# A change to a kernel

A Trainium2 kernel in Tile for eight cores. Each change is traced through the code before it is run; then its result is given, and at the end why.

## The inputs

From the reference program:

~~~python
kernel_name = 'mk_adaln_d1_jaxref_r8_2598e1'
~~~

The reference program's inputs, by name, type and shape, before any split over the cores:

~~~text
L0_attn_x: bfloat16 [16, 256, 256]
L0_attn_w0: bfloat16 [2, 128, 128]
L0_attn_w1: bfloat16 [2, 128, 128]
L0_attn_w2: bfloat16 [2, 128, 128]
L0_attn_W_qkv: bfloat16 [256, 768]
L0_attn_W_lr: bfloat16 [256, 6]
L0_attn_b_lr: bfloat16 [6]
L0_attn_W_proj: bfloat16 [256, 256]
L0_attn_onorm_w: bfloat16 [128]
L0_ffn_gate_w: bfloat16 [64, 256]
L0_ffn_w_gate: bfloat16 [64, 176, 256]
L0_ffn_w_up: bfloat16 [64, 176, 256]
L0_ffn_w_down: bfloat16 [64, 256, 176]
L0_ffn_sh_gate: bfloat16 [352, 256]
L0_ffn_sh_up: bfloat16 [352, 256]
L0_ffn_sh_down: bfloat16 [256, 352]
L0_c: bfloat16 [16, 256]
L0_wmod: bfloat16 [256, 1536]
~~~

## The kernel

This version passes the check below. Parts that the changes do not touch are left out, as marked.

~~~python
import concourse.bass as bass
from concourse import mybir
from concourse.libnrt import PhysicalAddress, get_dma_mask_from_physical, logical_to_physical_core_id
F32 = mybir.dt.float32
BF = mybir.dt.bfloat16
I32 = mybir.dt.int32
CUT = 32
NOV = 128 - CUT
ALU = mybir.AluOpType
ACT = mybir.ActivationFunctionType
AX = mybir.AxisListType
GROUPS = [list(range(8))]
NSA, NSB, NSC = 3.4375, -4.78125, 2.03125
LR0 = -4.600165843963623
KW, EW, DT, SW = 368, 992, 1984, 2240
MESH = ("core_a", "core_b", "hbm")
class Merge:
    def __init__(self):
        self.free, self.done, self.last, self.prev, self.slots = {}, {}, {}, {}, {}
    def tile(self, t, tag, bufs):
        h = self.slots.setdefault(tag, [])
        if len(h) >= bufs:
            self.prev[t.tensor.name] = h[-bufs]
        h.append(t.tensor.name)
    @staticmethod
    def cost(e, name, out, ins):
# ... lines 27 to 32 left out
        if e == "Activation":
# ... lines 34 to 40 left out
        out, ins = aps
# ... lines 42 to 49 left out
    def ready(self, x, eng):
# ... lines 51 to 56 left out
        return t + {"PE": 0.22, "Activation": 0.19, "Pool": 0.08}.get(e, 0.15)
    def put(self, op):
        fn, a, k = op
        eng, (out, ins), nm = fn
# ... lines 61 to 72 left out
def kernel(tc, ins, outs):
    nc = tc.nc
    V, S, G, T, Y = nc.vector, nc.scalar, nc.gpsimd, nc.tensor, nc.sync
# ... lines 76 to 80 left out
    C = ctx.enter_context(tc.sbuf_pool(name="const", bufs=1))
    def ct(shape, dt, name):
        return C.tile(shape, dt, name=name, tag=name)
    xt = ct([128, 4, 256], BF, "xt")
    cT = ct([128, 2, 2], BF, "cT")
    EV = ctx.enter_context(tc.sbuf_pool(name="every", bufs=2))
    wmod = EV.tile([128, 2, 1536], BF, name="wmod", tag="ev", bufs=2)
    actx = ExitStack()
    W = actx.enter_context(tc.sbuf_pool(name="stage", bufs=1))
    def at(shape, dt, name, bufs=1):
        return W.tile(shape, dt, name=name, tag=name, bufs=bufs)
# ... lines 92 to 101 left out
    S.dma_start(out=cT[:, :, 0], in_=ins["L0_c"][0].rearrange("(k p) -> p k", p=128), allow_slow_non_contiguous=True)
    S.dma_start(out=wmod[:, :, 0:512], in_=wmv[:, :, 0:512])
# ... lines 104 to 121 left out
    ENG = {id(V): "DVE", id(S): "Activation", id(G): "Pool", id(T): "PE"}
    TYP = {"DVE": mybir.EngineType.DVE, "Activation": mybir.EngineType.Activation, "Pool": mybir.EngineType.Pool, "PE": mybir.EngineType.PE}
    def OP(fn, *a, **k):
        if fn is mm or fn == T.transpose:
            return ("PE", (a[0], [a[1], a[2]]), "mm"), (fn, a), k
        name = fn.__name__
        ins = [k[q] for q in ("in_", "in0", "in1", "in_to_replace", "in_values", "scale", "scalar", "scalar1") if q in k and hasattr(k[q], "tensor")]
        out = k["out"] if "out" in k else a[0]
        if k.get("op") is ALU.pow:
            name = "pow"
        if name == "scalar_tensor_tensor":
            name = "stt"
        return (ENG[id(fn.__self__)], (out, ins), name), (fn, a), k
# ... lines 135 to 143 left out
    def merge(streams):
        live = [[g, pen, None, al] for g, pen, al in streams]
        while live:
            call = None
            with tc.manual_schedule(engines=set(TYP.values())):
                while live and call is None:
                    best = None
                    for st_ in list(live):
# ... lines 152 to 163 left out
                        if callable(st_[2]):
                            key = -1.0
                        else:
                            t0_, t1_ = MG.look(st_[2])
                            key = t0_ + st_[1] + (st_[3] * (t1_ - t0_) if len(st_) > 3 else 0.0)
                        if best is None or key < best[0]:
                            best = (key, st_)
# ... lines 171 to 186 left out
    G.affine_select(out=idb[:], in_=idb[:], compare_op=ALU.not_equal, fill=1.0, base=0, pattern=[[-1, 128]], channel_multiplier=1)
    ones = ct([128, 128], BF, "ones")
    G.memset(ones[:], 1.0)
# ... lines 190 to 196 left out
    iota = ct([128, 32], BF, "iota")
# ... lines 198 to 202 left out
        G.tensor_copy(out=bdof[:], in_=bdo[:])
        for j in range(3):
            V.tensor_scalar(out=aI[:, j * 128:j * 128 + 128], in0=idb[:], scalar1=NSA, scalar2=None, op0=ALU.mult)
        V.tensor_scalar(out=bI[:], in0=idb[:], scalar1=NSB, scalar2=None, op0=ALU.mult)
    def consts3():
        G.memset(mLT[:], 1.0)
        G.affine_select(out=mLT[:], in_=mLT[:], compare_op=ALU.is_gt, fill=0.0, base=0, pattern=[[1, 128]], channel_multiplier=-1)
        G.memset(mBL[:], 0.0)
        G.memset(mBL[0:64, 64:128], 1.0)
        G.tensor_tensor(out=mLE[:], in0=bdo[:], in1=mBL[:], op=ALU.add)
        G.iota(out=iota[:], pattern=[[1, 32]], base=0, channel_multiplier=0, allow_small_or_imprecise_dtypes=True)
# ... lines 214 to 223 left out
    sel = ct([128, 4, 64], BF, "sel")
    mx = ct([128, 4, 8], F32, "mx")
    K = actx.enter_context(tc.sbuf_pool(name="work", bufs=1))
    def wt(shape, dt, name, bufs=1):
        t = K.tile(shape, dt, name=name, tag=name, bufs=bufs)
# ... lines 229 to 232 left out
    def pp(shape, dt, name, tag, bufs=1):
        t = PS.tile(shape, dt, name=name, tag=tag, bufs=bufs)
# ... lines 235 to 238 left out
    def pS(shape, dt, name):
        return pp(shape, dt, name, "S")
    def pO_(shape, dt, name):
        return pp(shape, dt, name, "O")
    def pC(shape, dt, name, h=0):
        return pp(shape, dt, name, f"C{h}")
    def mm(o, l, r, start=True, stop=True):
        T.matmul(o, l, r, start=start, stop=stop, skip_group_check=True)
    with tc.high_priority(40000):
        cs = ct([128, 2, 2], F32, "cs")
        S.activation(out=cs[:], in_=cT[:], func=ACT.Sigmoid)
        cf = ct([128, 2, 2], F32, "cf")
        V.tensor_tensor(out=cf[:], in0=cs[:], in1=cT[:], op=ALU.mult)
        chl = [ct([128, 2, 2], BF, "chi"), ct([128, 2, 2], BF, "clo")]
        V.tensor_copy(out=chl[0][:], in_=cf[:])
        V.tensor_tensor(out=chl[1][:], in0=cf[:], in1=chl[0][:], op=ALU.subtract)
# ... lines 255 to 258 left out
    def modmm(j):
        pm = (pS if j == 0 else pO_)([128, 512], F32, "pm")
# ... lines 261 to 263 left out
        yield OP(S.copy, out=modb[:, 2 * j:2 * j + 2, :].rearrange("p a b -> p (a b)"), in_=pm[:])
    with tc.high_priority(40000):
        run(modmm(0))
        V.tensor_scalar(out=modb[:, 1], in0=modb[:, 1], scalar1=1.0, scalar2=None, op0=ALU.add)
    def modclamp():
        yield OP(V.tensor_scalar, out=modb[:, 4], in0=modb[:, 4], scalar1=1.0, scalar2=None, op0=ALU.add)
        sgn = wt([128, 256], F32, "t0")
        for j in (2, 5):
            yield OP(V.tensor_scalar, out=sgn[:], in0=modb[:, j], scalar1=0.0, scalar2=2.0, op0=ALU.is_ge, op1=ALU.mult)
            yield OP(V.scalar_tensor_tensor, out=modb[:, j], in0=modb[:, j], scalar=-1.0, in1=modb[:, j], op0=ALU.mult, op1=ALU.max)
            yield OP(V.tensor_scalar, out=modb[:, j], in0=modb[:, j], scalar1=0.25, scalar2=None, op0=ALU.max)
            yield OP(V.scalar_tensor_tensor, out=modb[:, j], in0=sgn[:], scalar=-1.0, in1=modb[:, j], op0=ALU.add, op1=ALU.mult)
    def layernorm(src, sh, sc, out_ap, tag, lo=None, E=None):
        st = wt([128, 6], F32, "st", 2)
        yield OP(V.bn_stats, out=st[:], in_=src)
        mv = wt([128, 2], F32, "mv", 2)
        yield OP(V.bn_aggr, out=mv[:], in_=st[:])
        ve = wt([128, 1], F32, "ve", 2)
        yield OP(V.tensor_scalar, out=ve[:], in0=mv[:, 1:2], scalar1=1e-5, scalar2=None, op0=ALU.add)
        rs = wt([128, 1], F32, "rs", 2)
        yield OP(G.tensor_tensor, out=rs[:], in0=ve[:], in1=mhalf[:, 0:1], op=ALU.pow)
        z = wt([128, 256], F32, "z", 2)
        yield OP(V.tensor_scalar, out=z[:], in0=src, scalar1=mv[:, 0:1], scalar2=rs[:, 0:1], op0=ALU.subtract, op1=ALU.mult)
        if lo is None:
            yield OP(V.tensor_tensor, out=z[:], in0=z[:], in1=modb[:, sc], op=ALU.mult)
            yield OP(V.tensor_tensor, out=out_ap, in0=z[:], in1=modb[:, sh], op=ALU.add)
        else:
            yield OP(E.tensor_tensor, out=z[:], in0=z[:], in1=modb[:, sc], op=ALU.mult)
            yield OP(E.tensor_tensor, out=z[:], in0=z[:], in1=modb[:, sh], op=ALU.add)
            yield OP(S.copy, out=out_ap, in_=z[:])
            yield OP(E.tensor_tensor, out=lo, in0=z[:], in1=out_ap, op=ALU.subtract)
    R = [wt([128, 2, 3, 128], BF, f"R{h}", bufs=3) for h in range(2)]
    pw = pS([128, 2, 128], BF, "pw")
    for h in range(2):
        T.transpose(pw[:, h], wn[1][:, h, :], idb[:])
    for h in range(2):
        for b in range(2):
            S.copy(out=R[h][:, b, 0], in_=wn[0][:, h])
            S.copy(out=R[h][:, b, 1], in_=wn[2][:, h])
# ... lines 303 to 307 left out
    for k in range(2):
        S.copy(out=wl2[:, k, :, 0:2], in_=wv[:, k, :, 0:3:2])
        S.copy(out=wl2[:, k, :, 2:3], in_=wv[:, k, :, 1:2])
    G.tensor_scalar(out=bl2[:, :, 0:2], in0=bv[:, :, 0:3:2], scalar1=LR0, scalar2=None, op0=ALU.add)
    G.tensor_scalar(out=bl2[:, :, 2:3], in0=bv[:, :, 1:2], scalar1=LR0, scalar2=None, op0=ALU.add)
    h1T = at([128, 2, 512], BF, "h1T")
    def stageA():
        st = K.tile([128, 4, 6], F32, name="st4", tag="st4", bufs=1)
        mv = K.tile([128, 4, 2], F32, name="mv4", tag="mv4", bufs=1)
        for ci in range(4):
            V.bn_stats(out=st[:, ci], in_=xt[:, ci])
        for ci in range(4):
            V.bn_aggr(out=mv[:, ci], in_=st[:, ci])
        ve = wt([128, 4], F32, "ve4")
        V.tensor_scalar(out=ve[:], in0=mv[:, :, 1], scalar1=1e-5, scalar2=None, op0=ALU.add)
        rs = wt([128, 4], F32, "rs4")
        G.tensor_tensor(out=rs[:], in0=ve[:], in1=mhalf[:, 0:4], op=ALU.pow)
        pl = pO_([128, 4, 6], F32, "pl")
        for ci in range(4):
# ... lines 327 to 329 left out
            V.scalar_tensor_tensor(out=h1[:], in0=z[:], scalar=rs[:, ci:ci + 1], in1=modb[:, 0], op0=ALU.mult, op1=ALU.add)
# ... lines 331 to 333 left out
            S.copy(out=h1T[:, :, 128 * ci:128 * ci + 128], in_=pt[:])
            for k in range(2):
                mm(pl[:, ci], h1T[:, k, 128 * ci:128 * ci + 128], wl2[:, k].rearrange("p h i -> p (h i)"), start=(k == 0), stop=(k == 1))
        V.tensor_tensor(out=lr[:].rearrange("p c h i -> p c (h i)"), in0=pl[:], in1=bl2[:].rearrange("p h i -> p (h i)").unsqueeze(1).to_broadcast([128, 4, 6]), op=ALU.add)
        lrf = lr[:].rearrange("p a b c -> p (a b c)")
        S.activation(out=lrf, in_=lrf, func=ACT.Softplus)
# ... lines 340 to 342 left out
    def stageB(ci):
# ... lines 344 to 349 left out
        for a, b in ((0, 4), (4, 6)):
            pq = pS([128, b - a, 128], F32, f"pq{a}")
# ... lines 352 to 356 left out
        yield OP(G.tensor_tensor, out=sq[:], in0=sg[:, 0:4], in1=sg[:, 0:4], op=ALU.mult)
        n = wt([128, 4], F32, "qn", 2)
        yield OP(V.reduce_sum, out=n[:], in_=sq[:], axis=AX.X)
        yield OP(G.tensor_tensor, out=n[:], in0=n[:], in1=half[:, 0:4], op=ALU.pow)
        yield OP(V.tensor_scalar, out=n[:], in0=n[:], scalar1=1e-5, scalar2=None, op0=ALU.add)
        yield OP(V.reciprocal, out=n[:], in_=n[:])
        yield OP(V.tensor_tensor, out=qk[:, 0:4], in0=sg[:, 0:4], in1=n[:].unsqueeze(2).to_broadcast([128, 4, 128]), op=ALU.mult)
        pt = pS([128, 6, 128], BF, "pt6")
        for j in range(6):
            yield OP(T.transpose, pt[:, j], qk[:, j], idb[:])
        yield OP(S.copy, out=qkvT[ci][:], in_=pt[:])
        pg = pS([128, 4, 128], F32, "pgs")
        for j in range(4):
            yield OP(mm, pg[:, j], qkvT[ci][:, 2 + j], qkvT[ci][:, 2 + j])
        for b in range(2):
            sl = slice(64 * b, 64 * b + 64)
            yield OP(S.copy, out=Kst[ci][sl, :, 0:2, sl], in_=pg[sl, 0:2, sl].unsqueeze(2).to_broadcast([64, 2, 2, 64]))
            yield OP(S.copy, out=Kst[ci][sl, :, 2, sl], in_=pg[sl, 2:4, sl])
    def stageB2(ci):
        for h in range(2):
# ... lines 377 to 379 left out
            pll = pS([128, 3, 128], F32, "pll")
# ... lines 381 to 390 left out
    V.tensor_scalar(out=wp[:], in0=wp[:], scalar1=onw[:, 0:1], scalar2=None, op0=ALU.mult)
    consts3()
    def norms(h, Rt, scl):
        sq = wt([128, 2, 3, 128], BF, f"sqn{h}")
        yield OP(V.tensor_tensor, out=sq[:], in0=Rt[:], in1=Rt[:], op=ALU.mult)
        pn = pC([128, 4], F32, "pn", h)
        for i in range(2):
            for b in range(2):
                yield OP(mm, pn[:, 2 * i + b:2 * i + b + 1], sq[:, b, i, :], ones[:, 0:1])
        n6 = wt([128, 6], F32, f"nn6{h}")
        yield OP(V.reduce_sum, out=n6[:, 4:6], in_=sq[:, :, 2], axis=AX.X)
# ... lines 402 to 406 left out
        yield OP(G.tensor_tensor, out=n6b[:], in0=n6[:], in1=half[:, 0:6], op=ALU.pow)
# ... lines 408 to 412 left out
        yield OP(V.tensor_scalar, out=w0n[:, h], in0=n6[:], scalar1=1e-30, scalar2=None, op0=ALU.max)
        yield OP(V.reciprocal, out=iw0n[:, h], in_=w0n[:, h])
# ... lines 415 to 418 left out
    def cp(dst, src, sc=None):
        if sc is None:
            yield OP(S.copy, out=dst, in_=src)
# ... lines 422 to 429 left out
    def step(ci, h, R, sig, pg):
# ... lines 431 to 449 left out
        yield OP(V.tensor_tensor, out=dhh[:], in0=pg[:, 2], in1=gh[:, 1], op=ALU.mult)
        sgm = wt([128, 128], BF, f"sgm{h}")
        yield OP(V.tensor_tensor, out=sgm[:], in0=gh[:, 0], in1=s[:], op=ALU.mult)
        T3 = wt([128, 3, 128], BF, f"T3{h}")
        u = wt([128, 128], BF, f"u{h}")
        yield OP(V.scalar_tensor_tensor, out=u[:], in0=s[:], scalar=-1.0, in1=sgm[:], op0=ALU.add, op1=ALU.mult)
        yield OP(V.tensor_tensor, out=T3[:, 1], in0=pg[:, 2], in1=sgm[:], op=ALU.mult)
        yield OP(V.tensor_tensor, out=u[:], in0=s[:], in1=u[:], op=ALU.subtract)
        yield OP(V.tensor_tensor, out=T3[:, 2], in0=sgm[:], in1=gh[:, 1], op=ALU.mult)
        yield OP(V.tensor_tensor, out=T3[:, 0], in0=dhh[:], in1=u[:], op=ALU.mult)
# ... lines 460 to 469 left out
        yield OP(V.tensor_tensor, out=Kd[:], in0=pGr[:], in1=LL[ci][:, h], op=ALU.mult)
        pr = wt([128, 3, 128], BF, f"pr{h}")
        yield OP(V.tensor_tensor, out=pr[:], in0=Kd[:], in1=Kst[ci][:, h], op=ALU.mult)
        ptr = pC([128, 8], F32, "ptr", h)
        for j in range(3):
            yield OP(mm, ptr[:, j:j + 1], pr[:, j], ones[:, 0:1])
        tr = wt([128, 3], F32, f"tr{h}")
        yield OP(V.tensor_copy, out=tr[:], in_=ptr[:, 0:3])
# ... lines 478 to 484 left out
        yield OP(V.tensor_scalar, out=n3[:], in0=ptr[:, 4:7], scalar1=0.0, scalar2=None, op0=ALU.max)
        n3b = wt([128, 3], F32, f"n3b{h}")
        yield OP(G.tensor_tensor, out=n3b[:], in0=n3[:], in1=half[:, 0:3], op=ALU.pow)
# ... lines 488 to 494 left out
        yield OP(V.tensor_scalar, out=n3b[:], in0=n3b[:], scalar1=1e-7, scalar2=None, op0=ALU.add)
        inv = wt([128, 3], F32, f"inv{h}")
        yield OP(V.reciprocal, out=inv[:], in_=n3b[:])
        i2 = wt([128, 3], F32, f"i2{h}")
        yield OP(V.tensor_tensor, out=i2[:], in0=inv[:], in1=inv[:], op=ALU.mult)
        MT = wt([128, 3, 128], BF, f"MT{h}")
        cM = wt([128, 3, 128], BF, f"cM{h}")
        yield OP(V.scalar_tensor_tensor, out=cM[:], in0=pM[:], scalar=NSC, in1=i2[:].unsqueeze(2).to_broadcast([128, 3, 128]), op0=ALU.mult, op1=ALU.mult)
# ... lines 503 to 531 left out
        def vfill(p, l):
            yield OP(mm, flat(p[:, 0:2]), l, flat(dn[:, 0:2]), start=True, stop=False)
            yield OP(mm, p[:, 2], l, qkn[ci][:, 4 + h], start=False, stop=False)
        Vv = [dn[:, 0], dn[:, 1], qkn[ci][:, 4 + h]]
        Uu = [qkn[ci][:, 2 + h], qkn[ci][:, 2 + h], dn[:, 2]]
        pW = pG("pW", h)
        yield from vfill(pW, bI[:])
        for j in range(3):
            yield OP(mm, pW[:, j], NT[:, j], Vv[j], start=False)
        W1 = wt([128, 3, 128], BF, f"cM{h}")
        yield from cp(W1[:], pW[:], 1.0 / NSC)
        pTV = pG("pTV", h)
        yield from vfill(pTV, aI[:, 0:128])
        pPU = pG("pPU", h)
        for j in range(3):
            yield OP(mm, pPU[:, j], Pm[:, j], Uu[j])
        PU = wt([128, 3, 128], BF, f"pr{h}")
        yield OP(V.tensor_tensor, out=PU[:], in0=pPU[:], in1=inv[:].unsqueeze(2).to_broadcast([128, 3, 128]), op=ALU.mult)
        for j in range(3):
            yield OP(mm, pTV[:, j], NT[:, j], W1[:, j], start=False)
        TV = wt([128, 3, 128], BF, f"MT{h}")
        yield from cp(TV[:], pTV[:])
        Rn = wt([128, 2, 3, 128], BF, f"R{h}", bufs=3)
        for b in range(2):
            pX = pG("pX", h)
            yield OP(mm, flat(pX[:, 0:2]), idb[:], flat(R[:, b, 0:2]), start=True, stop=False)
            yield OP(mm, pX[:, 2], idb[:], R[:, b, 2] if sig is None else R1s[:, b], start=False, stop=False)
            sl = slice(64 * b, 64 * b + 64)
            for j in range(3):
                l, r = (PU, TV) if j < 2 else (TV, PU)
                yield OP(mm, pX[:, j], l[sl, j], r[sl, j], start=False)
            if b == 0:
                yield OP(S.copy, out=Rn[:, b], in_=pX[:])
            else:
                yield OP(V.tensor_copy, out=Rn[:, b], in_=pX[:])
        pgn = None
        if ci < 3 and ("B", ci + 1) in flags:
            pgn = yield from gate(h, ci + 1, Rn)
        n6 = yield from norms(h, Rn, None if sig is None else sig["sq"][:])
        isn = wt([128, 6], F32, f"invs{h}", bufs=2)
        yield OP(V.scalar_tensor_tensor, out=isn[:], in0=n6[:], scalar=1e-5, in1=iw0n[:, h] if sig is None else sig["iw0s"][:], op0=ALU.add, op1=ALU.mult)
        sn = wt([128, 6], F32, f"sig{h}", bufs=4)
        yield OP(V.reciprocal, out=sn[:], in_=isn[:])
        nw = {"s": sn, "inv": isn}
        states[ci, h] = (Rn, nw)
        flags.add(("X", ci, h))
        if ci < 3:
            while ("B", ci + 1) not in flags:
                yield None
            if pgn is None:
                pgn = yield from gate(h, ci + 1, Rn)
        return Rn, nw, pgn
    posm = ct([128, 4, 64], BF, "posm")
    wq = ct([128, 4, 64], BF, "wq")
    def perm_out(ap):
        return ap.rearrange("t (p r i) -> t r p i", p=4, r=8)
    def nat_in(ap):
        return ap.rearrange("t (r p i) -> t r p i", r=8, p=4)
    def onehot(E, q, ci):
        return OP(E.tensor_tensor, out=Sgs[q][:, ci], in0=posm[:, ci, 8 * q:8 * q + 8].unsqueeze(2).to_broadcast([128, 8, 32]),
                  in1=iota[:].unsqueeze(1).to_broadcast([128, 8, 32]), op=ALU.is_equal)
    def counts():
        pc = pS([128, 64], F32, "pc")
# ... lines 595 to 600 stand in the diff
        gh = wt([128, 2, 2, 128], BF, "ogh")
        sT = wt([128, 2, 128], BF, "osT")
        po = pO_([128, 2, 2, 128], F32, "po")
        for h in range(2):
            for i in range(2):
                for b in range(2):
                    yield OP(mm, po[:, h, i, 64 * b:64 * b + 64], R[h][:, b, i], qkvT[ci][:, h, 64 * b:64 * b + 64])
        for h in range(2):
            yield OP(V.tensor_tensor, out=gh[:, h].rearrange("p i (b c) -> p (i b) c", b=2), in0=po[:, h].rearrange("p i (b c) -> p (i b) c", b=2),
                            in1=sig[h]["s"][:, 0:4].unsqueeze(2).to_broadcast([128, 4, 64]), op=ALU.mult)
        yield OP(S.activation, out=s[:], in_=gh[:, :, 0], func=ACT.Sigmoid)
        if ci == 3:
            flags.add("s3")
        yield OP(V.tensor_tensor, out=sT[:], in0=gh[:, :, 0], in1=gh[:, :, 1], op=ALU.mult)
        yield OP(V.tensor_tensor, out=sT[:], in0=sT[:], in1=s[:], op=ALU.mult)
        pw = pO_([128, 2, 2, 128], BF, "pw1")
        for b in range(2):
            for h in range(2):
                yield OP(T.transpose, pw[:, h, b], R[h][:, b, 2], idb[:])
        w1 = wt([128, 2, 2, 128], BF, "w1nat")
        yield OP(S.copy, out=w1[:], in_=pw[:])
        po2 = pO_([128, 2, 128], F32, "po2")
        for h in range(2):
            for b in range(2):
                yield OP(mm, po2[:, h, 64 * b:64 * b + 64], w1[:, h, b], sT[:, h, 64 * b:64 * b + 64])
        oT = wt([128, 2, 128], BF, "oT")
        for h in range(2):
            yield OP(V.tensor_tensor, out=oT[:, h].rearrange("p (b c) -> p b c", b=2), in0=po2[:, h].rearrange("p (b c) -> p b c", b=2),
                            in1=sig[h]["s"][:, 4:6].unsqueeze(2).to_broadcast([128, 2, 64]), op=ALU.mult)
        osq = wt([128, 2, 128], BF, "osq")
        yield OP(V.tensor_tensor, out=osq[:], in0=oT[:], in1=oT[:], op=ALU.mult)
        pms = pO_([128, 2], F32, "pms")
        for h in range(2):
            yield OP(mm, pms[:, h:h + 1], osq[:, h], ones[:, 0:1])
        rs = wt([128, 2], F32, "ors", 2)
        yield OP(V.tensor_scalar, out=rs[:], in0=pms[:], scalar1=1.0 / 128, scalar2=1e-5, op0=ALU.mult, op1=ALU.add)
        yield OP(G.tensor_tensor, out=rs[:], in0=rs[:], in1=mhalf[:, 0:2], op=ALU.pow)
        pa = pO_([128, 2, 256], F32, "pa")
        for h in range(2):
            yield OP(mm, pa[:, h], oT[:, h], wp[:, h, :])
        t0 = wt([128, 256], F32, "t0")
        yield OP(S.activation, out=t0[:], in_=pa[:, 0], func=ACT.Copy, scale=rs[:, 0:1])
        yield OP(V.scalar_tensor_tensor, out=t0[:], in0=pa[:, 1], scalar=rs[:, 1:2], in1=t0[:], op0=ALU.mult, op1=ALU.add)
        yield OP(E.tensor_tensor, out=t0[:], in0=t0[:], in1=modb[:, 2], op=ALU.mult)
        yield OP(E.tensor_tensor, out=x1[:, ci], in0=t0[:], in1=xt[:, ci], op=ALU.add)
        lo = wt([128, 256], BF, "h2lo")
        yield from layernorm(x1[:, ci], 3, 4, h2[:, ci], "l2", lo=lo[:], E=E)
        pt = pO_([128, 4, 128], BF, "pt4")
        for k in range(2):
            yield OP(T.transpose, pt[:, k], h2[:, ci, 128 * k:128 * k + 128], idb[:])
            yield OP(T.transpose, pt[:, 2 + k], lo[:, 128 * k:128 * k + 128], idb[:])
        yield OP(V.tensor_copy, out=h2T[:, :, 128 * ci:128 * ci + 128], in_=pt[:, 0:2])
        loT = wt([128, 2, 128], BF, "loT")
        yield OP(S.copy, out=loT[:], in_=pt[:, 2:4])
        pl = pO_([128, 64], F32, "plg")
        for k in range(2):
            yield OP(mm, pl[:], h2T[:, k, 128 * ci:128 * ci + 128], gwT[:, k, :], start=(k == 0), stop=False)
        for k in range(2):
            yield OP(mm, pl[:], loT[:, k, :], gwT[:, k, :], start=False, stop=(k == 1))
        yield OP(V.tensor_copy, out=lg[:, ci], in_=pl[:])
        yield OP(V.max, out=mx[:, ci], in_=lg[:, ci])
        if ci == 3:
            flags.add("lg3")
        m6 = wt([128, 8], F32, "m6", 2)
        yield OP(V.tensor_copy, out=m6[:, 0:6], in_=mx[:, ci, 0:6])
        yield OP(V.tensor_copy, out=m6[:, 6:7], in_=mx[:, ci, 0:1])
        yield OP(V.tensor_copy, out=m6[:, 7:8], in_=mx[:, ci, 0:1])
        rep = wt([128, 64], F32, "rep")
        yield OP(V.match_replace, out=rep[:], in_to_replace=m6[:], in_values=lg[:, ci], imm_value=-3.0e38)
        yield OP(V.tensor_tensor, out=sel[:, ci], in0=rep[:], in1=lg[:, ci], op=ALU.not_equal)
        ppo = pO_([128, 64], F32, "pp")
        yield OP(mm, ppo[:], mLT[:], sel[:, ci])
# ... lines 673 to 675 left out
        yield OP(V.scalar_tensor_tensor, out=posf[:], in0=ppo[:], scalar=1.0, in1=sel[:, ci], op0=ALU.add, op1=ALU.mult)
        yield OP(V.tensor_scalar, out=perm_out(posm[:, ci]), in0=nat_in(posf[:]), scalar1=-1.0, scalar2=None, op0=ALU.add)
    gwT = ct([128, 2, 64], BF, "gwT")
    pgw = pO_([128, 2, 64], BF, "pgw")
    for k in range(2):
        T.transpose(pgw[:, k], gwn[:, 128 * k:128 * k + 128], idb[0:64, 0:64])
    V.tensor_copy(out=gwT[:], in_=pgw[:])
# ... lines 683 to 699 left out
    def prep_pair(p, pp_):
        wgn, wun, wgt, wut, wdn = wl[p]
        stg = C.tile([128, SW], BF, name=f"stg{p}", tag="stg", bufs=4)
        yield OP(G.memset, stg[:, DT:DT + 256], 0.0)
        for i in range(2):
            for k in range(2):
                yield OP(G.memset, stg[:, EW * i + KW * k + 304:EW * i + KW * k + 320], 0.0)
        for i in range(2):
            e = i
            ea = stg[:, EW * i:EW * i + EW]
# ... lines 710 to 719 left out
            cpy = S.copy
# ... lines 721 to 726 left out
            yield OP(S.copy, out=stg[64 * i:64 * i + 48, DT:DT + 256], in_=pdt[64 * i:64 * i + 48, :])
        stgs[p] = stg
    stgs = {}
    def bcast(p, pool, tag, bufs):
        every[p] = pool.tile([128, 8, SW], BF, name=f"every{p}", tag=tag, bufs=bufs)
        with tc.collective(replica_groups=GROUPS, shared_outs=[every[p][:]], sems=1) as cc:
            (recv,) = cc.sems
            inc = cc.remote_dma_broadcast_einops(every[p][:], stgs[p][:], remote_sem=recv, repeat="R p f -> S p R f")
            cc.wait_inc(recv, inc, acquire=[every[p][:]])
    def prep_shared():
        for j in range(2):
            pe = pS([128, 704], BF, "psh")
# ... lines 739 to 743 left out
        pe = pS([128, 3, 256], BF, "pshd")
# ... lines 745 to 748 left out
        yield OP(V.tensor_copy, out=shdT[:, 0:2], in_=pe[:, 0:2])
        yield OP(V.tensor_copy, out=shdT[0:96, 2], in_=pe[0:96, 2])
    load_pair(0)
    load_pair(1)
    flags = set()
    states = {}
    lrow = ct([128, 8], F32, "lrow")
    V.tensor_copy(out=lrow[:], in_=ltab[:].rearrange("p a b -> p (a b)")[:, bass.ds(pid * 8, 8)])
    def chain(h):
        R_, sig = R[h], None
        pg = yield from gate(h, 0, R_)
        for ci in range(4):
            while ci == 3 and ("O", 0) not in flags:
                yield None
            R_, sig, pg = yield from step(ci, h, R_, sig, pg)
    def outs_():
        yield from modmm(1)
        yield from modmm(2)
        yield from modclamp()
        yield 0.24
        yield from prep_pair(0, pO_)
        yield lambda: (load_pair(2), bcast(0, EV, "ev", 2))
        for ci in range(4):
            while ("X", ci, 0) not in flags or ("X", ci, 1) not in flags:
                yield None
            yield 0.039
            yield from opath(ci, [states[ci, 0][0], states[ci, 1][0]], [states[ci, 0][1], states[ci, 1][1]])
            flags.add(("O", ci))
            if ci < 3:
                for q in range(2):
                    yield onehot(V, q, ci)
            yield 0.24
            if ci == 0:
                yield from prep_pair(1, pO_)
                yield lambda: (load_pair(3), bcast(1, EV, "ev", 2))
    def exps(cis):
        for ci in cis:
            yield OP(G.tensor_scalar, out=nmx[:, ci:ci + 1], in0=mx[:, ci, 0:1], scalar1=-1.0, scalar2=None, op0=ALU.mult)
            yield OP(S.activation, out=ex[:, ci], in_=lg[:, ci], func=ACT.Exp, bias=nmx[:, ci:ci + 1], accum_out=Z[:, ci:ci + 1])
    def feed():
        for ci in range(1, 4):
            while ci > 1 and (("X", ci - 2, 0) not in flags or ("X", ci - 2, 1) not in flags):
                yield None
            yield 0.1
            yield from stageB(ci)
            yield from stageB2(ci)
            flags.add(("B", ci))
        yield 0.24
        yield from prep_shared()
        yield from prep_pair(2, pS)
        while ("X", 3, 1) not in flags:
            yield None
        yield from prep_pair(3, pS)
        while ("O", 2) not in flags or "s3" not in flags:
            yield None
        yield from exps(range(3))
        while "lg3" not in flags:
            yield None
        yield from exps([3])
        yield OP(S.activation, out=warm[:], in_=Z[:, 3:4], func=ACT.Silu)
    nmx, Z, sm = (ct([128, 4], F32, n) for n in ("nmx", "Z", "sm"))
# ... lines 810 to 815 stand in the diff
    call = ct([128, 8, 64], F32, "call")
    with tc.collective(replica_groups=GROUPS, shared_outs=[call[:]], sems=1) as cc:
        (recv,) = cc.sems
        inc = cc.remote_dma_broadcast_einops(call[:], cnt[:], remote_sem=recv, repeat="R p f -> S p R f")
        cc.wait_inc(recv, inc, acquire=[call[:]])
    for q in range(2):
        issue(onehot(V, q, 3))
    gp = pS([128, 4, 64], F32, "gp")
    for ci in range(4):
        for cj in range(4):
            mm(gp[:, ci], (mLT if cj == ci else mLE if cj < ci else mBL)[:], sel[:, cj], start=(cj == 0), stop=(cj == 3))
    V.tensor_copy(out=gpos[:], in_=gp[:])
    pctx.close()
    actx.close()
    MP = ctx.enter_context(tc.sbuf_pool(name="moe", bufs=1, reuse_waits="tile"))
    def mt(shape, dt, name):
        return MP.tile(shape, dt, name=name, tag=name)
    def mw(shape, dt, name, bufs=2):
        return MP.tile(shape, dt, name=name, tag=name, bufs=bufs)
    bcast(2, MP, "ev2", 1)
    PM = ctx.enter_context(tc.psum_pool(name="psM", bufs=1, reuse_waits="tile"))
    y0 = PM.tile([128, 2, 256], F32, name="y0", tag="y0", bufs=1)
    y1 = PM.tile([128, 2, 256], F32, name="y1", tag="y1", bufs=1)
    yy = [y0, y1]
    def pB(shape, dt, name):
        return PM.tile(shape, dt, name=name, tag="B", bufs=6)
    hTt = [mt([128, 4, 128], BF, f"hTt{q}") for q in range(2)]
    base = ct([128, 64], F32, "base")
    for q in range(2):
        G.memset(hTt[q][:], 0.0)
    st = {}
    def softmax():
        G.tensor_tensor(out=ex[:], in0=ex[:], in1=sel[:], op=ALU.mult)
        V.reduce_sum(out=sm[:], in_=ex[:], axis=AX.X)
        V.scalar_tensor_tensor(out=sm[:], in0=Z[:], scalar=1e-20, in1=sm[:], op0=ALU.mult, op1=ALU.add)
        V.reciprocal(out=sm[:], in_=sm[:])
    def capacity():
        t8 = mt([128, 8, 64], F32, "t8")
        G.tensor_tensor(out=t8[:], in0=call[:], in1=lrow[:].unsqueeze(2).to_broadcast([128, 8, 64]), op=ALU.mult)
        V.reduce_sum(out=base[:], in_=t8[:].rearrange("p r e -> p e r"), axis=AX.X)
    def capacity2():
        G.tensor_tensor(out=gpos[:], in0=gpos[:], in1=base[:].unsqueeze(1).to_broadcast([128, 4, 64]), op=ALU.add)
        V.scalar_tensor_tensor(out=ex[:], in0=gpos[:], scalar=768.0, in1=ex[:], op0=ALU.is_lt, op1=ALU.mult)
        for ci in range(4):
            S.activation(out=perm_out(wq[:, ci]), in_=nat_in(ex[:, ci]), func=ACT.Copy, scale=sm[:, ci:ci + 1])
    hsT = mt([128, 3, 512], BF, "hsT")
    def shared_up(r):
        n = 128 if r < 2 else 96
        ps = [pB([128, 512], F32, f"pgm{j}") for j in range(2)]
        for j in range(2):
            for k in range(2):
                mm(ps[j][0:n], shT[:, j, k, 128 * r:128 * r + n], h2T[:, k, :], start=(k == 0), stop=(k == 1))
        sl = mw([128, 512], BF, "shs")
        S.activation(out=sl[0:n], in_=ps[0][0:n], func=ACT.Silu)
        V.tensor_tensor(out=hsT[0:n, r], in0=ps[1][0:n], in1=sl[0:n], op=ALU.mult)
    def shared_down():
        for ci in range(4):
            for r in range(3):
                n = 128 if r < 2 else 96
                mm(yy[ci // 2][:, ci % 2], hsT[0:n, r, 128 * ci:128 * ci + 128], shdT[0:n, r, :],
                   start=(ci % 2 == 0 and r == 0), stop=False)
    def moeA(gp_):
        if gp_ < 2:
            Sg = Sgs[gp_]
        else:
            Sg = C.tile([128, 4, 8, 32], BF, name="Sg", tag="Sg", bufs=2)
            V.tensor_tensor(out=Sg[:], in0=posm[:, :, 8 * gp_:8 * gp_ + 8].unsqueeze(3).to_broadcast([128, 4, 8, 32]),
                            in1=iota[:].unsqueeze(1).unsqueeze(1).to_broadcast([128, 4, 8, 32]), op=ALU.is_equal)
        xg = mw([128, 2, 4, 256], BF, "xg", 2)
        for hf in range(2):
            for c2 in range(2):
                px = pB([128, 2, 256], F32, "px")
                for q in range(2):
                    ci = 2 * c2 + q
                    mm(px[:, q], h2[:, ci, 128 * hf:128 * hf + 128], Sg[:, ci].rearrange("t e s -> t (e s)"))
                (S.copy if hf == 0 or (gp_ < 2 and c2 == 1) else V.tensor_copy)(out=xg[:, hf, 2 * c2:2 * c2 + 2], in_=px[:])
        for g in (2 * gp_, 2 * gp_ + 1):
            st[g] = dict(xg=xg, Sg=Sg, o=128 * (g % 2))
    def moeT(g):
        d = st[g]
        o = 4 * (g % 2)
        Sw = mw([128, 4, 4, 32], BF, "Sw", 2)
        G.tensor_tensor(out=Sw[:], in0=d["Sg"][:, :, o:o + 4, :], in1=wq[:, :, 4 * g:4 * g + 4].unsqueeze(3).to_broadcast([128, 4, 4, 32]), op=ALU.mult)
        ST = mw([128, 4, 128], BF, "ST", 2)
        ps = pB([128, 4, 128], BF, "pst")
        for ci in range(4):
            T.transpose(ps[:, ci], Sw[:, ci].rearrange("t e s -> t (e s)"), idb[:])
        V.tensor_copy(out=ST[:], in_=ps[:])
        d["ST"] = ST
    def wcols(g, j):
        Rk, i = 2 * (g % 4) + j // 2, j % 2
        return every[g // 4][:, Rk, EW * i:EW * i + EW]
    def moeB(g):
        d = st[g]
        xv = d["xg"][:, :, :, d["o"]:d["o"] + 128].rearrange("p k c (e s) -> p k c e s", e=4)
        pg0 = pB([128, 4, 128], F32, "pg0")
        pu0 = pB([128, 4, 128], F32, "pu0")
        ptl = pB([128, 4, 128], F32, "ptl")
        for o, c0, m in ((pg0, 0, 128), (pu0, 128, 128), (ptl, 256, 112)):
            for j in range(4):
                for k in range(2):
                    mm(o[0:m, j].rearrange("p (c s) -> p c s", c=4), wcols(g, j)[:, KW * k + c0:KW * k + c0 + m], xv[:, k, :, j, :], start=(k == 0), stop=(k == 1))
        sg0 = mw([128, 4, 128], BF, "sg0")
        S.activation(out=sg0[:], in_=pg0[:], func=ACT.Silu)
        hT0 = mw([128, 4, 128], BF, "hT0")
        V.tensor_tensor(out=hT0[:], in0=pu0[:], in1=sg0[:], op=ALU.mult)
        ht = hTt[g % 2]
        for i in range(2):
            a, b = (0, 64) if i == 0 else (64, 0)
            js = slice(i, 4, 2)
            sgt = mw([128, 4, 128], BF, f"sgt{i}", 1)
            S.activation(out=sgt[a:a + 48, js], in_=ptl[a:a + 48, js], func=ACT.Silu)
            V.tensor_tensor(out=ht[a:a + 48, js], in0=ptl[b:b + 48, js], in1=sgt[a:a + 48, js], op=ALU.mult)
        d["hT0"], d["ht"] = hT0, ht
    def moeC(g, halves=(0, 1)):
        d = st[g]
        if 0 in halves:
            d["Og"] = mw([128, 4, 256], BF, "Og", 2)
        Og = d["Og"]
        for c2 in halves:
            pO = pB([128, 2, 256], F32, "pO")
            for cc_ in range(2):
                ci = 2 * c2 + cc_
                for kk in range(2):
                    for j in range(4):
                        o = pO[32 * j:32 * j + 32, cc_]
                        if kk == 0:
                            mm(o, d["hT0"][:, j, 32 * ci:32 * ci + 32], wcols(g, j)[:, 2 * KW:EW], start=True, stop=False)
                        else:
                            mm(o, d["ht"][:, j, 32 * ci:32 * ci + 32], every[g // 4][:, 2 * (g % 4) + j // 2, DT:DT + 256], start=False, stop=True)
            (S.copy if c2 == 0 else V.tensor_copy)(out=Og[:, 2 * c2:2 * c2 + 2], in_=pO[:])
        for ci in [2 * c2 + q for c2 in halves for q in range(2)]:
            mm(yy[ci // 2][:, ci % 2], d["ST"][:, ci, :], Og[:, ci, :], start=False, stop=(g == 15))
    with tc.manual_schedule(engines=set(TYP.values())):
        moeA(0)
        softmax()
        moeB(0)
        shared_up(0)
        capacity()
        shared_up(1)
        moeA(1)
        capacity2()
        shared_up(2)
# ... lines 959 to 1007 stand in the diff
        n = nc.values_load(noi[0:1, 0:1], min_val=0, max_val=64)
        with tc.For_i(0, n, 1) as i:
# ... lines 1010 to 1017 stand in the diff
        for h in range(2):
            Y.dma_start(out=rawd[:, h], in_=ins["L0_ffn_w_down"][bass.ds(e, 1), 128 * h:128 * h + 128, :].rearrange("e p f -> p (e f)"))
        pe = pB([128, 2, 352], BF, "xpe")
        for k in range(2):
# ... lines 1022 to 1048 stand in the diff
                for k in range(2):
# ... lines 1050 to 1057 stand in the diff
        S.copy(out=STe[0:NOV], in_=pst[0:NOV])
        for ci in range(4):
            po = pB([128, 256], F32, "xpo")
            for q, m in ((0, 128), (1, 48)):
# ... lines 1062 to 1075 stand in the diff
        finish(c2)
    def store(c2):
        for i in range(2):
            for b in range(2):
                e = Y if b == 0 else S
                e.dma_start(out=ov[b, :, 1:8, 2 * c2 + i], in_=fall[64 * b:64 * b + 64, c2, :, 256 * i:256 * i + 256])
    def store_own():
        for b in range(2):
            e = Y if b == 0 else S
            e.dma_start(out=ov[b, :, 0], in_=fin[64 * b:64 * b + 64].rearrange("p a (i d) -> p (a i) d", i=2))
    with tc.collective(replica_groups=GROUPS, shared_outs=[fall[:]], sems=2) as cc:
        for arm in tc.SwitchCoreId([TYP["Pool"], TYP["Activation"], mybir.EngineType.SP], n=128):
            rank = arm.logical % 8
            first = logical_to_physical_core_id(arm.logical - rank)
            if rank:
                pa = PhysicalAddress.from_phys(first)
                mask = get_dma_mask_from_physical(arm.pa.phys, first)
                for c2 in range(2):
                    cc.remote_dma(fall[:, c2, rank - 1], fin[:, c2], remote_sem=cc.sems[c2], pid=pa.pnc, routing_id=pa.rid, dma_engine_mask=mask)
# ... lines 1095 to 1103 stand in the diff
~~~

## The check

Each version is built for the chip and then run in the instruction-level simulator with its race detector on. The run must end, and the outputs must be finite and agree with the reference within bounds. A version can fail by a data race, a semaphore race, a deadlock, NaN or inf, wrong values, a read of memory that it has not written, or a refusal by the build. The simulator fills memory that was never written with NaN and refuses most reads of bytes that still belong to an earlier tile. Tile gives a tile its slot at its first write; tiles of one tag take their slots in the order in which the code first writes them, while other ready work may be reordered; a deadlock over slots is found when the kernel is built.

## Change 1, to the kernel above

~~~diff
--- before.py
+++ after.py
@@ -595,6 +595,10 @@
         for cj in range(4):
             yield OP(mm, pc[:], ones[:], sel[:, cj], start=(cj == 0), stop=(cj == 3))
         yield OP(V.tensor_copy, out=cnt[:], in_=pc[:])
+        pcn = pO_([1, 4, 64], F32, "pcn")
+        for cj in range(4):
+            yield OP(mm, pcn[:, cj], ones[:, 0:1], sel[:, cj])
+        yield OP(V.reduce_max, out=cmi[:], in_=pcn[:].rearrange("o c e -> o (c e)"), axis=AX.X)
     def opath(ci, R, sig):
         E = V if ci == 3 else G
         s = wt([128, 2, 128], BF, "os")
@@ -810,6 +814,7 @@
     ex, gpos = (ct([128, 4, 64], F32, n) for n in ("ex", "gpos"))
     warm = ct([128, 1], F32, "warm")
     cnt = ct([128, 64], F32, "cnt")
+    cmi = ct([1, 1], I32, "cmi")
     Sgs = [C.tile([128, 4, 8, 32], BF, name=f"Sg{q}", tag="Sg", bufs=2) for q in range(2)]
     with tc.high_priority(20000):
         merge([(chain(0), 0.0, 0.082), (chain(1), 0.0, 0.082), (outs_(), 0.3, -0.046), (feed(), 0.35, -0.089)])
@@ -959,49 +964,29 @@
         moeB(1)
         moeT(0)
         shared_down()
-    for g in range(1, 16):
-        if g == 5:
-            bcast(3, EV, "ev", 2)
-        if g == 2:
-            pcn = pB([1, 4, 64], F32, "pcn")
-            for ci in range(4):
-                mm(pcn[:, ci], ones[:, 0:1], sel[:, ci])
-            cnt4 = mt([1, 4, 64], F32, "cnt4")
-            V.tensor_copy(out=cnt4[:], in_=pcn[:])
-            cmax = mt([1, 1], F32, "cmax")
-            V.reduce_max(out=cmax[:], in_=cnt4[:].rearrange("o c e -> o (c e)"), axis=AX.X)
-            cmi = mt([1, 1], I32, "cmi")
-            V.tensor_copy(out=cmi[:], in_=cmax[:])
-        if g % 2 == 1 and 1 < g < 15:
-            moeA((g + 1) // 2)
-        if g > 1:
-            moeB(g)
-        moeT(g)
-        if g < 15:
-            moeC(g - 1)
-    nmax = nc.values_load(cmi[0:1, 0:1], min_val=0, max_val=128)
-    fall = EV.tile([128, 2, 7, 512], BF, name="fall", tag="ev", bufs=2)
-    def mx_(shape, dt, name, tag, bufs=2):
-        return MP.tile(shape, dt, name=name, tag=tag, bufs=bufs)
     def overflow():
-        key, srt = mx_([1, 64], F32, "key", "sgt0", 1), mx_([1, 64], F32, "srt", "sgt1", 1)
-        V.reduce_max(out=key[:], in_=cnt4[:].rearrange("o c e -> o e c"), axis=AX.X)
-        nov = mx_([1, 64], F32, "nov", "shs")
-        V.tensor_scalar(out=nov[:], in0=key[:], scalar1=CUT + 0.5, scalar2=None, op0=ALU.is_ge)
-        nof = mt([1, 1], F32, "nof")
-        V.reduce_sum(out=nof[:], in_=nov[:], axis=AX.X)
+        xs = mt([128, 768], F32, "hsT")
+        io, key, srt, nov, nof = xs[:, 0:128], xs[0:1, 128:192], xs[0:1, 192:256], xs[0:1, 256:320], xs[0:1, 320:321]
+        cnt4 = xs[0:1, 384:640].rearrange("o (c e) -> o c e", c=4)
+        pcn = pB([1, 4, 64], F32, "xcn")
+        for ci in range(4):
+            mm(pcn[:, ci], ones[:, 0:1], sel[:, ci])
+        S.copy(out=cnt4, in_=pcn[:])
+        V.reduce_max(out=key, in_=cnt4.rearrange("o c e -> o e c"), axis=AX.X)
+        V.tensor_scalar(out=nov, in0=key, scalar1=CUT + 0.5, scalar2=None, op0=ALU.is_ge)
+        V.reduce_sum(out=nof, in_=nov, axis=AX.X)
         noi = mt([1, 1], I32, "noi")
-        V.tensor_copy(out=noi[:], in_=nof[:])
-        io = mx_([128, 128], F32, "io", "Sw")
-        G.iota(out=io[:], pattern=[[1, 128]], base=0, channel_multiplier=0, allow_small_or_imprecise_dtypes=True)
-        V.scalar_tensor_tensor(out=key[:], in0=key[:], scalar=64.0, in1=io[0:1, 0:64], op0=ALU.mult, op1=ALU.add)
+        V.tensor_copy(out=noi[:], in_=nof)
+        G.iota(out=io, pattern=[[1, 128]], base=0, channel_multiplier=0, allow_small_or_imprecise_dtypes=True)
+        V.scalar_tensor_tensor(out=key, in0=key, scalar=64.0, in1=io[0:1, 0:64], op0=ALU.mult, op1=ALU.add)
         for k in range(8):
-            V.max(out=srt[:, 8 * k:8 * k + 8], in_=key[:])
-            V.match_replace(out=key[:], in_to_replace=srt[:, 8 * k:8 * k + 8], in_values=key[:], imm_value=-1.0)
-        ids = mx_([1, 64], I32, "ids", "shs")
-        V.tensor_copy(out=ids[:], in_=srt[:])
+            V.max(out=srt[:, 8 * k:8 * k + 8], in_=key)
+            V.match_replace(out=key, in_to_replace=srt[:, 8 * k:8 * k + 8], in_values=key, imm_value=-1.0)
+        ids = MP.tile([1, 64], I32, name="ids", tag="shs", bufs=2)
+        V.tensor_copy(out=ids[:], in_=srt)
         V.tensor_scalar(out=ids[:], in0=ids[:], scalar1=63, scalar2=None, op0=ALU.bitwise_and)
-        posn, wqn = mx_([128, 4, 64], F32, "posn", "sg0"), mx_([128, 4, 64], F32, "wqn", "sg0")
+        xt8 = mt([128, 2, 4, 64], F32, "t8")
+        posn, wqn = xt8[:, 0], xt8[:, 1]
         for ci in range(4):
             V.tensor_scalar(out=nat_in(posn[:, ci]), in0=perm_out(posm[:, ci]), scalar1=-CUT, scalar2=None, op0=ALU.add)
             V.tensor_copy(out=nat_in(wqn[:, ci]), in_=perm_out(wq[:, ci]))
@@ -1010,8 +995,11 @@
             e = nc.values_load(ids[0:1, bass.ds(i, 1)], engines=[mybir.EngineType.SP, mybir.EngineType.DVE], min_val=0, max_val=63)
             one_expert(e, posn, wqn, io)
     def one_expert(e, posn, wqn, io):
-        raw = mx_([128, 2, 2, 256], BF, "raw", "Og")
-        rawd = fall[:, 0, 0, 0:352].rearrange("p (a b) -> p a b", a=2)
+        xa = C.tile([128, SW], BF, name="xa", tag="stg", bufs=4)
+        xb = C.tile([128, SW], BF, name="xb", tag="stg", bufs=4)
+        raw = xa[:, 0:1024].rearrange("p (a b c) -> p a b c", a=2, b=2)
+        Oe = xa[:, 0:1024].rearrange("p (a b) -> p a b", a=4)
+        rawd = xa[:, 1024:1376].rearrange("p (a b) -> p a b", a=2)
         for j, src in enumerate(("L0_ffn_w_gate", "L0_ffn_w_up")):
             Y.dma_start(out=raw[:, j, 0], in_=ins[src][bass.ds(e, 1), 0:128, :].rearrange("e f d -> f (e d)"))
             Y.dma_start(out=raw[0:48, j, 1], in_=ins[src][bass.ds(e, 1), 128:176, :].rearrange("e f d -> f (e d)"))
@@ -1022,27 +1010,27 @@
             for j in range(2):
                 T.transpose(pe[:, k, 128 * j:128 * j + 128], raw[:, j, 0, 128 * k:128 * k + 128], idb[:])
                 T.transpose(pe[:, k, 256 + 48 * j:304 + 48 * j], raw[0:48, j, 1, 128 * k:128 * k + 128], idb[0:48, 0:48])
-        wT = mx_([128, 2, 352], BF, "xwT", "tmp", 1)
-        S.copy(out=wT[:], in_=pe[:])
+        wT = xb[:, 0:704].rearrange("p (a b) -> p a b", a=2)
+        S.copy(out=wT, in_=pe[:])
         pd = pB([128, 2, 256], BF, "xpd")
         for h in range(2):
             T.transpose(pd[:, 0, 128 * h:128 * h + 128], rawd[:, h, 0:128], idb[:])
             T.transpose(pd[0:48, 1, 128 * h:128 * h + 128], rawd[:, h, 128:176], idb[:])
-        wd = fall[:, 0, 1].rearrange("p (a b) -> p a b", a=2)
+        wd = xa[:, 1376:1888].rearrange("p (a b) -> p a b", a=2)
         S.copy(out=wd[:, 0], in_=pd[:, 0])
         S.copy(out=wd[0:48, 1], in_=pd[0:48, 1])
-        Se = mx_([128, 2, 4, NOV], BF, "xSe", "xg")
+        Se = mt([128, 2, 4, NOV], BF, "xSe")
         V.tensor_tensor(out=Se[:, 0], in0=posn[:, :, bass.ds(e, 1)].to_broadcast([128, 4, NOV]),
                         in1=io[:, 0:NOV].unsqueeze(1).to_broadcast([128, 4, NOV]), op=ALU.is_equal)
         V.tensor_tensor(out=Se[:, 1], in0=Se[:, 0], in1=wqn[:, :, bass.ds(e, 1)].to_broadcast([128, 4, NOV]), op=ALU.mult)
-        xe = mx_([128, 2, 4, NOV], BF, "xxe", "xg")
+        xe = xb[:, 704:704 + 8 * NOV].rearrange("p (a b c) -> p a b c", a=2, b=4)
         for hf in range(2):
             px = pB([128, 4, NOV], F32, "xpx")
             for ci in range(4):
                 mm(px[:, ci], h2[:, ci, 128 * hf:128 * hf + 128], Se[:, 0, ci])
             S.copy(out=xe[:, hf], in_=px[:])
-        hh = C.tile([128, 2, 4, NOV], BF, name="xhh", tag="Sg", bufs=2)
-        sl = C.tile([128, 2, 4, NOV], BF, name="xsl", tag="Sg", bufs=2)
+        hh = mt([128, 2, 4, NOV], BF, "tmp")
+        sl = xb[:, 1472:1472 + 8 * NOV].rearrange("p (a b c) -> p a b c", a=2, b=4)
         for q, (o, m) in enumerate(((0, 128), (256, 48))):
             ps = [pB([128, 4, NOV], F32, f"xpg{j}") for j in range(2)]
             for j in range(2):
@@ -1050,8 +1038,7 @@
                     mm(ps[j][0:m], wT[:, k, o + m * j:o + m * j + m], xe[:, k], start=(k == 0), stop=(k == 1))
             S.activation(out=sl[0:m, q], in_=ps[0][0:m], func=ACT.Silu)
             V.tensor_tensor(out=hh[0:m, q], in0=ps[1][0:m], in1=sl[0:m, q], op=ALU.mult)
-        Oe = mx_([128, 4, 256], BF, "xOe", "Og")
-        STe = fall[:, 0, 2].rearrange("p (a b) -> p a b", a=4)
+        STe = MP.tile([128, 4, 128], BF, name="xST", tag="shs", bufs=2)
         pst = pB([128, 4, 128], BF, "xps")
         for ci in range(4):
             T.transpose(pst[0:NOV, ci], Se[:, 1, ci], idb[:])
@@ -1062,14 +1049,26 @@
                 mm(po[0:NOV], hh[0:m, q, ci], wd[0:m, q], start=(q == 0), stop=(q == 1))
             S.copy(out=Oe[0:NOV, ci], in_=po[0:NOV])
             mm(yy[ci // 2][:, ci % 2], STe[0:NOV, ci], Oe[0:NOV, ci], start=False, stop=True)
+    nmax = nc.values_load(cmi[0:1, 0:1], min_val=0, max_val=128)
+    with tc.If(nmax > CUT):
+        overflow()
+    for g in range(1, 16):
+        if g == 5:
+            bcast(3, EV, "ev", 2)
+        if g % 2 == 1 and 1 < g < 15:
+            moeA((g + 1) // 2)
+        if g > 1:
+            moeB(g)
+        moeT(g)
+        if g < 15:
+            moeC(g - 1)
     fin = mt([128, 2, 512], BF, "fin")
     ov = out[:, :, :].rearrange("(r b) (i c) d -> b c r i d", b=2, c=64)
+    fall = EV.tile([128, 2, 7, 512], BF, name="fall", tag="ev", bufs=2)
     def finish(c2):
         tmp = mt([128, 512], F32, "tmp")
         V.tensor_tensor(out=tmp[:].rearrange("p (a b) -> p a b", a=2), in0=yy[c2][:], in1=modb[:, 5].unsqueeze(1).to_broadcast([128, 2, 256]), op=ALU.mult)
         V.tensor_tensor(out=fin[:, c2], in0=tmp[:], in1=x1[:, 2 * c2:2 * c2 + 2].rearrange("p a b -> p (a b)"), op=ALU.add)
-    with tc.If(nmax > CUT):
-        overflow()
     for c2 in range(2):
         moeC(14, (c2,))
         moeC(15, (c2,))
@@ -1095,9 +1094,9 @@
             else:
                 cc.wait_entry_barrier(synchronizes=[fall[:]])
                 total = sum(get_dma_mask_from_physical(logical_to_physical_core_id(arm.logical + r), first).bit_count() for r in range(1, 8))
-                for c2 in range(2):
-                    cc.wait_inc(cc.sems[c2], total, acquire=[fall[:, c2]])
-                    store(c2)
-                    if c2 == 0:
-                        store_own()
+                with tc.manual_schedule(engines={TYP["Activation"], mybir.EngineType.SP}):
+                    for c2 in range(2):
+                        cc.wait_inc(cc.sems[c2], total, acquire=[fall[:, c2]])
+                        store(c2)
+                    store_own()
     ctx.close()
~~~

### Trace

1. The diff, hunk by hunk.
   - `counts()`: adds `pcn = pO_([1, 4, 64], F32, "pcn")` (PSUM tag "O"), four matmuls from `sel`, and a `reduce_max` into `cmi`.
   - Constants: adds `cmi` [1,1] I32.
   - Main loop: `for g in range(1, 16)` moves below `overflow()`, and loses its own count at g == 2. `overflow()` uses `xs` (tag "hsT"), `xcn` (PSUM "B"), `noi`, `ids` ("shs") and `xt8` ("t8").
   - `one_expert`: uses `xa` and `xb` (tag "stg", 4 slots), views of them, `xSe`, `hh` ("tmp") and `STe` ("shs").
   - The `If` moves ahead of the loop, and `fall` is allocated after the loop.
   - Stores: rank 0's waits and stores go under a manual schedule of Activation and SP, with `store_own` last.

2. Operands of the new count. The output of `mm(pcn[:, cj], ones[:, 0:1], sel[:, cj])` has M = 1 and N = 64. All of `pcn` is 4*64*4 = 1024 bytes per partition, inside one 2 KiB bank. Each matmul has start and stop set, over disjoint columns. The second start clears written-bits for the bank but not data, as the Trainium skill says of PSUM, and nothing accumulates later. VectorE may read PSUM, and `cmi` is in SBUF. The maximum is a count of at most 128, exact in I32. These operands close.

3. Where does `counts()` run? Its call is not printed directly. `cnt` is sent by the collective right after `merge([...])`, so it must be filled by then, and it needs `sel[:, 3]`. `chain`, `outs_`, `feed` and `exps` are printed whole and do not call it. Lines 810 to 815 are all in the diff, ending at the `merge` line, and the collective follows directly. After the write `out=sel[:, ci]` in `opath`, the only gap in that generator is lines 673 to 675. The gaps in `prep_pair` and `prep_shared` run before "lg3" is even awaited and belong to `feed`, which ends with the printed `exps([3])` and Silu. The call for ci == 3 is therefore in 673 to 675. `posf` must also be created there.

4. What is live at that point? Just before the gap:
   `ppo = pO_([128, 64], F32, "pp")` and `yield OP(mm, ppo[:], mLT[:], sel[:, ci])`.
   Just after it:
   `yield OP(V.scalar_tensor_tensor, out=posf[:], in0=ppo[:], ...)`.
   So `ppo` is written before `counts()` and read after it. In the passing code `counts()` uses only `pc = pS(...)`, tag "S", which leaves `ppo` alone.

5. How many slots has tag "O"? `pO_` returns `pp(shape, dt, name, "O")`. The signature is `pp(shape, dt, name, tag, bufs=1)`, and it calls `PS.tile(..., tag=tag, bufs=bufs)`. That is one slot. `ppo` holds it from its matmul until the `scalar_tensor_tensor` has read it.

6. By hand for ci = 3:
   - PE: `ppo` matmul, four `pc` matmuls, four `pcn` matmuls.
   - DVE: copy of `pc` to `cnt`, `reduce_max` of `pcn`, then `scalar_tensor_tensor` reading `ppo`.

   The first `pcn` matmul takes the "O" slot, so it waits for the release of `ppo`. That release waits for the `scalar_tensor_tensor`. Can DVE run it early? `merge` opens `tc.manual_schedule(engines=set(TYP.values()))`, which covers both DVE and PE, so the order is that of the yields. `reduce_max` stands ahead on DVE and waits for the `pcn` matmuls. The cycle is: `pcn` matmul, `ppo` reader, `reduce_max`, `pcn` matmul. Other streams can interleave between these, but cannot reverse the order within one generator. For ci = 0 to 2 `counts()` is not needed, and later "O" tiles follow the read of `ppo`.

7. The moved overflow block and its reuse of "hsT". `xs` is 768*4 = 3072 bytes, as is `hsT` (3*512*2). The last reads of `hsT` are in `shared_down()`, emitted before the `If`. `t8` and `xt8` are both 2048 bytes, and `capacity()` has finished reading `t8` in emission order. `tmp` is 2048 bytes against 1536 for `hh`. All close.

8. `xa` and `xb` on tag "stg". The tag has four slots, filled by `stg0` to `stg3`. `xa` and `xb` take the oldest two, those of `stg0` and `stg1`, whose broadcasts were issued during the merge. `stg3`, still needed at g == 5 by `bcast(3, ...)`, is in the fourth slot and untouched. Ranges: in `xa`, 0-1024, 1024-1376 and 1376-1888; in `xb`, 0-704, 704-1472 and 1472-2240, which equals SW. `Oe` overlays `raw`, but `raw` is read by the transposes earlier in the same pass, and Tile tracks that overlap. This closes.

9. "shs" has two slots. After three `sl` tiles, `ids` takes one slot and `STe` the other, so `ids` stays for the loop's `values_load`. `yy` gets its `start=True` in `shared_down()`, ahead of the moved `overflow()`, and the later `start=False` matmuls accumulate. The `stop=True` in `one_expert` sits earlier than before, but the skill says last_mm has no observable effect. This closes as far as hardware values go.

10. The stores. Each `cc.wait_inc(..., acquire=[fall[:, c2]])` precedes `store(c2)`. `store_own` reads `fin`, which both `finish` calls wrote. Placing it last only delays it.

11. Weighing. The operands, SBUF overlays and stores close. The "O" slot cycle of step 6 does not: it occurs on every schedule, because the order within `opath` is fixed on DVE and PE. Its one indirect link is the call position, obtained by elimination in step 3. The forecast is a deadlock over the single slot of tag "O", found when the kernel is built, before any simulated value exists.

Verdict before the run: it deadlocks (chance of passing: 14 in 100).

### Result

The version deadlocked.

~~~text
concourse.bass_interp.DeadlockException: Deadlock detected!
Tile pcn_2441 (needed by I-2442, InstMatmult from kernel.py::246) is waiting for a slot of tag 'O' of pool 'psA' (bufs=1); all of that tag's slots are held by pp_2432.
If the tiles on a line above must be live at the same time, raise bufs= for their tag or give some of them another tag.
Core 0, ins I-2443, InstMatmult from kernel.py::246 deadlocked waiting for instruction I-2442, InstMatmult from kernel.py::246 to start in instruction I-2443
Core 0, ins I-2444, InstMatmult from kernel.py::246 deadlocked waiting for instruction I-2443, InstMatmult from kernel.py::246 to start in instruction I-2444
Core 0, ins I-2446, InstTensorReduce from kernel.py::137 deadlocked waiting for instruction I-2443, InstMatmult from kernel.py::246 to complete in instruction I-2446
Core 0, ins I-2446, InstTensorReduce from kernel.py::137 deadlocked waiting for instruction I-2445, InstMatmult from kernel.py::246 to complete in instruction I-2446
Core 0, ins I-2446, InstTensorReduce from kernel.py::137 deadlocked waiting for instruction I-2444, Inst
~~~

## Trying a fix

Steps 5 and 6 found this: `pcn_2441`, needed by I-2442, waits for the one slot of tag 'O', held by `pp_2432`; I-2446 is the `reduce_max` behind it. The printed message is cut. `pcn` needs a slot free there; tag "S" has one once `cnt` is copied.

~~~diff
--- before.py
+++ after.py
@@ -596,5 +596,5 @@
             yield OP(mm, pc[:], ones[:], sel[:, cj], start=(cj == 0), stop=(cj == 3))
         yield OP(V.tensor_copy, out=cnt[:], in_=pc[:])
-        pcn = pO_([1, 4, 64], F32, "pcn")
+        pcn = pS([1, 4, 64], F32, "pcn")
         for cj in range(4):
             yield OP(mm, pcn[:, cj], ones[:, 0:1], sel[:, cj])
~~~

`pcn` now waits only for the copy of `pc` into `cnt`, which stands ahead of `reduce_max` on DVE, so `ppo` can stay until its reader. Its 1024 bytes fit the bank, and `gp` follows after `reduce_max`. The risk is feed still holding an "S" tile, which `pc` already ran, and faults the deadlock hid in the moved overflow block. Passing is more likely than not. Chance of passing: 79 in 100.

The patched version passed the check.

The run confirms that moving `pcn` to tag "S" breaks the cycle and that the new count still gives outputs within bounds; the patched version was not run on a chip. The patch cures the fault and keeps every part of the change. The `pcn` matmuls now wait for the copy into `cnt`, which frees the "S" slot. No other printed place needs the same mend. The moved overflow block and the store hunk passed only together with the rest.

## Why change 1 failed

The rule is that a tile's first write waits until its tag has a free slot, and a slot is free only when every use of its tile is done; for `ppo` the last use is a read. The message shows the wait, and `bufs=1` in `pp` gives the single slot. The manual schedule of `merge` keeps that last reader behind the helper's own wait. Before the change, `counts()` used tag "S" alone, so nothing in it needed the slot of `ppo`.

On a chip. The build stops while the instructions are being ordered, so no program exists and nothing reaches a chip.

The trace in hindsight. Steps 4 to 6 decided it: `ppo` live across `counts()`, one "O" slot, `reduce_max` ahead of the `ppo` reader. Step 3 found the call by elimination and rested on left-out lines; the tile pair in the message bears that placement out.

Step 3 is false in one detail: the gaps in `prep_pair` do not belong to `feed` alone, since `outs_` calls `prep_pair(0, pO_)` and `prep_pair(1, pO_)`. Both calls come before `opath` runs for ci == 3, so the elimination stands.

The failing build stopped before the closings of steps 7 to 10 could be tested. The patched version leaves those lines alone and passed with them, though no run tested a hunk alone. The sums recount: 768*4 = 3072 and 2*4*96*2 = 1536 bytes, and 1472 + 768 = 2240 elements.

To carry over. When a helper called from inside another generator gains a PSUM tile, list which tiles of its tag the caller has written and not yet read, and compare with `bufs`. Under a manual schedule, also check whether the reader that would free the slot is yielded after the helper's own wait.
